# A change to a kernel

A Trainium2 kernel in raw Bass. Each change is traced through the code before it is run; then its result is given, and at the end why.

## The reference

~~~python
import numpy as np
import jax
import jax.numpy as jnp
def _softmax(x, axis=-1):
    return jax.nn.softmax(x, axis=axis)
def _gelu(x):
    return jax.nn.gelu(x, approximate=True)
def _silu(x):
    return jax.nn.silu(x)
def _sigmoid(x):
    return jax.nn.sigmoid(x)
def _layernorm(x, axis=-1, eps=1e-05):
    m = jnp.mean(x, axis=axis, keepdims=True)
    v = jnp.var(x, axis=axis, keepdims=True)
    return (x - m) / jnp.sqrt(v + eps)
def _scatter_add(tgt, idx, src, axis=0):
    return tgt.at[idx].add(src)
def _segment_sum(src, seg, n):
    return jax.ops.segment_sum(src, seg, n)
kernel_name = 'mk_adj_resnorm_d1_adj_r2_bf5a75'
def setup_inputs(seed: int=0):
    np.random.seed(seed)
    _w = jnp.asarray
    def _rec_inputs():
        import jax
        import jax.numpy as jnp
        _gk = jax.random.key(seed)
        x = -0.0002928 + 1 * jax.random.normal(jax.random.fold_in(_gk, 1), (8, 1024, 128), jnp.float32)
        _a = jax.random.bernoulli(jax.random.fold_in(_gk, 2), 0.0078125, (8, 1024, 1024))
        _a = jnp.logical_or(_a, jnp.swapaxes(_a, -1, -2))
        _a = jnp.logical_or(_a, jnp.eye(1024, dtype=bool))
        adj = _a.astype(jnp.int32)
        return (x, adj)
    x, adj = _rec_inputs()
    def _L0_gnn_setup():
        import jax, jax.numpy as jnp
        import numpy as np
        B, N, D_IN, D_OUT, R = (8, 1024, 128, 128, 4)
        key = jax.random.key(seed)
        k1, k2, k3, k4 = jax.random.split(key, 4)
        x = jax.random.normal(k1, (B, N, D_IN), dtype=jnp.float32)
        adj = jnp.zeros((1,), dtype=jnp.float32)
        relation = jax.random.randint(k2, (B, N, N), 0, R + 1, dtype=jnp.int32)
        weight = jax.random.normal(k3, (R, D_IN, D_OUT), dtype=jnp.float32) * 0.05
        bias = jax.random.normal(k4, (D_OUT,), dtype=jnp.float32) * 0.05
        return {'x': x, 'adj': adj, 'relation': relation, 'weight': weight, 'bias': bias}
    _L0_gnn_all = _L0_gnn_setup()
    _L0_gnn_in = {k: v for k, v in _L0_gnn_all.items() if k in ('adj', 'weight', 'bias')}
    del _L0_gnn_all
    return {'x': x, 'adj': adj, 'L0_gnn_adj': _L0_gnn_in['adj'], 'L0_gnn_weight': _L0_gnn_in['weight'], 'L0_gnn_bias': _L0_gnn_in['bias']}
def reference(x, adj, L0_gnn_adj, L0_gnn_weight, L0_gnn_bias):
    import jax
    import jax.numpy as jnp
    def _L0_gnn_ref(x, adj, relation, weight, bias):
        import jax, jax.numpy as jnp
        import numpy as np
        B, N, D_IN, D_OUT, R = (8, 1024, 128, 128, 4)
        rel_ids = jnp.arange(1, weight.shape[0] + 1, dtype=relation.dtype)
        masks = (relation[None] == rel_ids[:, None, None, None]).astype(x.dtype)
        h = jnp.einsum('rbnm,bmd->rbnd', masks, x)
        y = jnp.einsum('rbnd,rdo->bno', h, weight)
        return y + bias
    x = _layernorm(x + _L0_gnn_ref(x, L0_gnn_adj, adj, L0_gnn_weight, L0_gnn_bias), axis=-1)
    return x
_drawn_inputs = setup_inputs
def setup_inputs(seed=0):
    import zlib
    import numpy as np
    out = dict(_drawn_inputs(seed))
    spreads = {}
    factors = {'L0_gnn_bias': 2.706}
    for name, (base, spread) in spreads.items():
        noise = np.random.default_rng([zlib.crc32(name.encode()), seed]).standard_normal(out[name].shape)
        drawn = base * np.exp(spread * noise) if base else spread * noise
        out[name] = jnp.asarray(drawn.astype(out[name].dtype))
    for name, factor in factors.items():
        out[name] = (out[name] * factor).astype(out[name].dtype)
    return out
~~~

## The kernel

This version passes the check below. Parts that the changes do not touch are left out, as marked.

~~~python
from contextlib import ExitStack
import concourse.bass as bass
from concourse import mybir
P = 128
FP32 = mybir.dt.float32
BF16 = mybir.dt.bfloat16
FP16 = mybir.dt.float16
INT32 = mybir.dt.int32
UINT16 = mybir.dt.uint16
FP8 = mybir.dt.float8e4
ALU = mybir.AluOpType
ACT = mybir.ActivationFunctionType
AX = mybir.AxisListType
EPS = 1e-5
LEAST = 2.0 ** -3
MOST = 2.0 ** 15
NEAR = 2.0 ** -12
SLOPE = 4.25 ** 0.5
OFFSET = -SLOPE * (0.5 - NEAR)
MIDDLE = 17.0 / 16.0
class Group:
    def __init__(self, b, first, count, index, place):
        self.b, self.first, self.count, self.index, self.place = b, first, count, index, place
        self.bank = index % 2
        self.units = range(first, first + count)
        self.us = slice(first, first + count)
        self.cols = slice(first * P, (first + count) * P)
class Rows:
    def __init__(self, b, first, count, index):
        self.b, self.first, self.count, self.index = b, first, count, index
        self.units = range(first, first + count)
        self.us = slice(first, first + count)
def adj_resnorm_kernel(nc, x, adj, weight, bias, out):
    B, N, D = x.shape
    R = weight.shape[0]
    J = N // P
    EARLY = 1
    ROOM = 4
    HALF = J // 2
    PAIRS = J // 2
    GU = 4
    FIRST_PACKED = 8
    T_BANKS = 4
    ADJ_SLOTS = 3
    assert J == 8 and R > 1 and B >= 4 and D == P
    def step(b):
        return J
    def rows_of(tensor, b, first, count):
        S = step(b)
        view = tensor[b].rearrange("(k p s) d -> p k s d", p=P, s=S)
        k, s = divmod(first, S)
        if count >= S:
            return view[:, k:k + count // S, :, :]
        return view[:, k, s:s + count, :]
    def units_of(tile, b, first, count):
        part = tile[:, first:first + count, :]
        return part.rearrange("p (k s) d -> p k s d", s=step(b)) if count >= step(b) else part
    def split(b):
        return [(0, 4), (4, 2), (6, 1), (7, 1)] if b == B - 1 else [(0, 4), (4, 4)]
    groups = []
    for b in range(B):
        for place, (first, count) in enumerate(split(b)):
            groups.append(Group(b, first, count, len(groups), place))
    sets = [Rows(b, 0, J, b) for b in range(B - 1)] + [Rows(B - 1, 0, 4, B - 1), Rows(B - 1, 4, 4, B)]
    LAST = len(groups) - 4
    def last_group_of(b):
        return max(g.index for g in groups if g.b == b)
    def group_of(b, u):
        return [g.index for g in groups if g.b == b and u in g.units][0]
    def ends_batch(g):
        return g.index == last_group_of(g.b)
    def unit_no(b, u):
        return J * b + u
    def pair_no(b, k):
        return PAIRS * b + k
    def alone(b, u):
        return b < EARLY
    def packed(b, k):
        return pair_no(b, k) >= FIRST_PACKED
    turns = []
    for b in range(B):
        for u in range(J):
            if packed(b, u // 2) and u % 2 == 0:
                continue
            turns.append(unit_no(b, u))
    def turn_of(b, u):
        return [n for n, v in enumerate(turns) if v >= unit_no(b, u)][0]
    def bank_of(turn):
        return (turn - len(turns)) % T_BANKS
    def loads_of(b, k):
        return 16 * len([c for c in range(b % ADJ_SLOTS, b + 1, ADJ_SLOTS) if not alone(c, 2 * k)])
    def pairs_checked_by(g):
        first = [3, 5, 7, 10]
        if g.index < len(first):
            return first[g.index]
        return min(2 * g.index + 4, PAIRS * B - 2)
    ctx = ExitStack()
    with ctx:
        def sb(name, shape, dt):
            return ctx.enter_context(nc.sbuf_tensor(name, shape, dt))
        def pb(name, shape, dt):
            return ctx.enter_context(nc.psum_tensor(name, shape, dt))
        def sem(name):
            return ctx.enter_context(nc.semaphore(name))
        ident = sb("ident", [P, P], BF16)
        whole_ident = sb("whole_ident", [P, P], FP32)
        ones = sb("ones", [P, 1], FP32)
        row_of_ones = sb("row_of_ones", [1, P], FP32)
        bias_row = sb("bias_row", [1, D], FP32)
        offset = sb("offset", [P, 1], FP32)
        eps = sb("eps", [P, 1], FP32)
        bias_sb = sb("bias_sb", [P, D], FP32)
        w_sb = sb("w_sb", [P, R, D], FP32)
        adj_sb = sb("adj_sb", [P, ADJ_SLOTS, J, N], INT32)
        bytes_of = sb("bytes_of", [P, ROOM, N, 2], FP8)
        mask_t = sb("mask_t", [P, 2, J, N], BF16)
        x_sb = sb("x_sb", [P, B, J, D], FP32)
        x_hi = sb("x_hi", [P, 2, J, D], FP16)
        x_lo = sb("x_lo", [P, 2, J, D], FP16)
        row_max = sb("row_max", [P, B, J], FP32)
        h_all = sb("h_all", [P, R, GU * P], FP32)
        rows = x_sb
        stats = sb("stats", [P, J, 6], FP32)
        moments = sb("moments", [P, B, J, 2], FP32)
        std = sb("std", [P, J], FP32)
        first_guess = sb("first_guess", [P, J], FP32)
        once, twice = (sb(name, [P, J], FP32) for name in ("once", "twice"))
        sixteenth, product, better = (sb(name, [P, J], FP32) for name in ("sixteenth", "product", "better"))
        minus_mean = sb("minus_mean", [P, J], FP32)
        rstd = sb("rstd", [P, B, J], FP32)
# ... lines 131 to 134 left out
        found = sb("found", [P, 1], FP32)
        again = sb("again", [1, 1], INT32)
        ids_t = [pb(f"ids_t{n}", [P, J, P], BF16) for n in range(T_BANKS)]
        h_ps = [pb(f"h_ps{n}", [P, GU * P], FP32) for n in range(2)]
        y_ps = pb("y_ps", [P, GU, D], FP32)
        small = pb("small", [P, 4, J], FP32)
        guess, square, whole, inverse = (small[:, n, :] for n in range(4))
        mean, variance = moments[:, :, :, 0], moments[:, :, :, 1]
        def y_of(g):
            if g.index <= LAST:
                return y_ps
            return ids_t[g.index - LAST][:, :, :].bitcast(FP32).rearrange("p j q -> p (j q)").rearrange("p (n d) -> p n d", d=D)
        s_w = sem("weights_loaded")
        s_bias = sem("bias_loaded")
        s_spread = sem("bias_spread")
        s_biased = sem("bias_ready")
        s_unit = [[sem(f"unit_loaded{b}{u}") if alone(b, u) else None for u in range(J)] for b in range(B)]
        s_x = [sem(f"x_loaded{b}") for b in range(B)]
# ... lines 153 to 157 left out
        s_whole = sem("whole_ident_ready")
        s_const = sem("constants_ready")
        s_still = sem("zeros_ready")
        s_tr = sem("units_transposed")
        s_mask = sem("units_masked")
        s_check = sem("pairs_checked")
        s_hi0, s_lo0 = sem("half_of_first_hi_ready"), sem("half_of_first_lo_ready")
        s_hi = sem("hi_ready")
        s_lo = sem("lo_ready")
        s_rm = sem("row_maxima_ready")
        s_xb = sem("xb_ready")
        s_prod = sem("groups_multiplied")
        s_h = sem("h_copied")
        s_y = sem("groups_projected")
        s_sum = sem("groups_summed")
# ... lines 173 to 177 left out
        s_rstd_last, s_shift_last = sem("last_rstd_ready"), sem("last_shift_ready")
        s_norm = sem("rows_normalised")
        s_aside = sem("last_rows_normalised_by_act")
# ... lines 181 to 183 left out
        s_again = sem("again_ready")
# ... lines 185 to 200 left out
        def second_pass(engine, program):
            engine.wait_ge(s_again, 1)
            with engine.If(engine.value_load(again[0:1, 0:1], min_val=0, max_val=P) > 0):
                engine.drain()
                wait_for_stores(engine)
                engine.sem_inc(s_entered, 1)
                engine.wait_ge(s_entered, 5)
                program(engine)
# ... lines 209 to 282 left out
        def _(sp):
            def load_x(b):
                sp.dma_start(units_of(x_sb[:, b], b, 0, J), rows_of(x, b, 0, J)).then_inc(s_x[b], 16)
            def load_unit(b, u):
                sp.dma_start(adj_sb[:, b, u:u + 1, :], rows_of(adj, b, u, 1)).then_inc(s_unit[b][u], 16)
# ... lines 288 to 291 left out
            def load_adj(b, k):
                slot = b % ADJ_SLOTS
                if b >= ADJ_SLOTS:
                    free(b, k)
                sp.dma_start(units_of(adj_sb[:, slot], b, 2 * k, 2), rows_of(adj, b, 2 * k, 2)).then_inc(s_adj[slot][k], 16)
# ... lines 297 to 300 left out
            for u in range(1, J):
                load_unit(0, u)
                if u == GU:
                    sp.dma_start(w_sb[:, 0, :], weight[0]).then_inc(s_w, 16)
            load_x(1)
            for b in range(EARLY, B):
                for k in range(PAIRS):
                    load_adj(b, k)
                    if k == PAIRS - 1 and b + 1 < B:
                        load_x(b + 1)
            for r in sets:
                sp.wait_ge(s_norm, r.index + 1)
                if r.index >= B - 2:
                    sp.wait_ge(s_aside, r.index - (B - 3))
                if r.index == B:
                    sp.wait_ge(s_done, 1)
# ... lines 317 to 320 left out
        def _(pool):
# ... lines 322 to 327 left out
            def split_hi(b):
                pool.wait_ge(s_x[b], 16)
                pool.wait_ge(s_prod, last_group_of(b - 2) + 1)
                pool.wait_ge(s_rm, b - 1)
                nc.gpsimd.tensor_copy(x_hi[:, b % 2], x_sb[:, b]).then_inc(s_hi, 1)
            def split_lo(b):
                pool.wait_ge(s_hi, b + 1)
                if b >= 2:
                    pool.wait_ge(s_prod, last_group_of(b - 2) + 1)
                nc.gpsimd.tensor_tensor(x_lo[:, b % 2], x_sb[:, b], x_hi[:, b % 2],
                                        ALU.subtract).then_inc(s_lo, 1)
            def add_bias(b):
                pool.wait_ge(s_lo, b + 1)
                nc.gpsimd.tensor_tensor(x_sb[:, b], x_sb[:, b],
                                        bias_sb[:, :].unsqueeze(1).to_broadcast([P, J, D]),
                                        ALU.add).then_inc(s_xb, 1)
            s_six, s_gg, s_vgg, s_better, s_minus = (sem(n) for n in ("sixteenth_ready", "first_product", "second_product",
                                                                      "factor_ready", "minus_mean_ready"))
            def roots(r):
                slot = r.b
                pool.wait_ge(s_var, r.index + 1)
                nc.gpsimd.tensor_scalar(sixteenth[:, r.us], variance[:, slot, r.us], EPS, -1.0 / 16.0,
                                        ALU.add, ALU.mult).then_inc(s_six, 1)
# ... lines 351 to 367 left out
            def normalise(r, units):
                if r.index == B:
                    pool.wait_ge(s_shift_last, 1)
                else:
                    pool.wait_ge(s_shift, r.index + 1)
                slot = r.b
                for u in units:
                    last = nc.gpsimd.tensor_scalar(rows[:, slot, u, :], rows[:, slot, u, :], rstd[:, slot, u:u + 1],
                                                   shift[:, slot, u:u + 1], ALU.mult, ALU.add)
                last.then_inc(s_norm, 1)
            pool.wait_ge(s_biased, 1)
            add_bias(0)
            for b in range(B - 1):
                if b:
                    split_hi(b + 1)
                split_lo(b + 1)
                add_bias(b + 1)
                if b >= 1:
                    roots(sets[b - 1])
# ... lines 387 to 395 left out
        def _(act):
# ... lines 397 to 413 left out
            def split_hi(b, js, loaded, signal):
                act.wait_ge(loaded, 16)
                nc.scalar.activation(x_hi[:, b % 2, js], x_sb[:, b, js], ACT.Copy).then_inc(signal, 1)
            def copy_h(g):
                act.wait_ge(s_prod, g.index + 1)
                nc.scalar.activation(h_all[:, g.bank, 0:g.count * P], h_ps[g.bank][:, 0:g.count * P], ACT.Copy,
                                     scale=0.5).then_inc(s_h, 1)
            def root(r):
                act.wait_ge(s_var, r.index + 1)
                nc.scalar.activation(std[:, r.us], variance[:, r.b, r.us], ACT.Sqrt, scale=0.25,
                                     bias=eps[:, 0:1]).then_inc(s_std, 1)
            def normalise(r, units):
                if r.index == B:
                    act.wait_ge(s_shift_last, 1)
                else:
                    act.wait_ge(s_shift, r.index + 1)
                for u in units:
                    last = nc.scalar.activation(rows[:, r.b, u, :], rows[:, r.b, u, :], ACT.Identity,
                                                bias=shift[:, r.b, u:u + 1], scale=rstd[:, r.b, u:u + 1])
                return last
            act.dma_start(units_of(x_sb[:, 0], 0, 0, J), rows_of(x, 0, 0, J)).then_inc(s_x[0], 16)
            act.dma_start(bias_row[:, :], bias.rearrange("(a d) -> a d", a=1)).then_inc(s_bias, 16)
            act.preload_act_table(ACT.Sqrt)
            split_hi(0, slice(0, HALF), s_x[0], s_hi0)
            split_hi(0, slice(HALF, J), s_x[0], s_hi)
            act.wait_ge(s_const, 1)
            check(0, 0)
            act.wait_ge(s_spread, 1)
            nc.scalar.activation(bias_sb[:, :], y_ps[:, 0, :], ACT.Copy).then_inc(s_biased, 1)
            check(0, 1)
            check(0, 2)
# ... lines 445 to 449 left out
                        root(sets[g.b - 1])
                    if n == 0 and g.index == 1:
                        split_hi(1, slice(0, J), s_x[1], s_hi)
            a, c, e, d = groups[LAST:]
            full, ra, rb = sets[B - 2:]
            copy_h(groups[LAST - 1])
            for k in (c.first // 2, e.first // 2):
                check(a.b, k)
            copy_h(a)
            root(full)
            normalise(full, full.units[4:5])
            copy_h(c)
            normalise(full, full.units[5:6])
            copy_h(e)
            root(ra)
            normalise(full, full.units[6:7])
            copy_h(d)
            normalise(full, full.units[7:]).then_inc(s_aside, 1)
            root(rb)
            normalise(ra, ra.units[2:]).then_inc(s_aside, 1)
            normalise(rb, rb.units[1:2]).then_inc(s_aside, 1)
            second_pass(act, second_act)
        @block.tensor
        def _(pe):
            def next_bank(turn):
                if turn >= T_BANKS:
                    pe.wait_ge(s_mask, turns[turn - T_BANKS] + 1)
                return ids_t[bank_of(turn)]
            def transpose_unit(b, u):
                slot = b % ADJ_SLOTS
                if alone(b, u):
                    pe.wait_ge(s_unit[b][u], 16)
                else:
                    pe.wait_ge(s_adj[slot][u // 2], loads_of(b, u // 2))
                bank = next_bank(turn_of(b, u))
                words = adj_sb[:, slot, u, :].bitcast(BF16).rearrange("p (k q s t) -> p k s t q", q=P, s=step(b), t=2)
                for j in range(J):
                    last = nc.tensor.transpose(bank[:, j, :], words[:, j // step(b), j % step(b), 0, :], ident[:, :])
                last.then_inc(s_tr, 1)
            def transpose_pair(b, k):
                at = pair_no(b, k)
                pe.wait_ge(s_check, at + 1)
                bank = next_bank(turn_of(b, 2 * k))
                words = bytes_of[:, at % ROOM].bitcast(BF16)[:, :, 0].rearrange("p (k q s) -> p k s q", q=P, s=step(b))
                for j in range(J):
                    last = nc.tensor.transpose(bank[:, j, :], words[:, j // step(b), j % step(b), :], ident[:, :])
                last.then_inc(s_tr, 1)
            def products(g, units, part):
                if part is x_hi:
                    pe.wait_ge(s_mask, unit_no(g.b, units[-1]) + 1)
                    if g.index:
                        pe.wait_ge(s_hi, g.b + 1)
                    if g.index >= 2 and units[0] == g.first:
                        pe.wait_ge(s_h, g.index - 1)
                elif g.index:
                    pe.wait_ge(s_lo, g.b + 1)
                to = slice((units[0] - g.first) * P, (units[-1] + 1 - g.first) * P)
                cols = slice(units[0] * P, (units[-1] + 1) * P)
                for j in range(J):
                    if g.index == 0 and units[0] == 0 and j % HALF == 0:
                        pe.wait_ge(((s_hi0, s_hi) if part is x_hi else (s_lo0, s_lo))[j // HALF], 1)
                    last = nc.tensor.matmul(h_ps[g.bank][:, to], part[:, g.b % 2, j, :], mask_t[:, g.b % 2, j, cols],
                                            start=(j == 0 and part is x_hi), stop=(j == J - 1 and part is x_lo))
                if part is x_lo and units[-1] == g.units[-1]:
                    last.then_inc(s_prod, 1)
            def project(g):
                pe.wait_ge(s_h, g.index + 1)
                if g.index == 0:
                    pe.wait_ge(s_w, 16)
                    pe.wait_ge(s_biased, 1)
                elif g.index <= LAST:
                    pe.wait_ge(s_sum, g.index)
                for n in range(g.count):
                    last = nc.tensor.matmul(y_of(g)[:, n, :], h_all[:, g.bank, n * P:(n + 1) * P], w_sb[:, 0, :],
                                            start=g.index < len(groups) - 1, stop=True)
                last.then_inc(s_y, 1)
            def add_x(g):
                pe.wait_ge(s_whole, 1)
                pe.wait_ge(s_xb, g.b + 1)
                nc.tensor.matmul(y_of(g)[:, 0, :], whole_ident[:, :], x_sb[:, g.b, g.first, :], start=True, stop=False)
            def idle_turns(n, count=GU):
                for _ in range(n):
                    nc.tensor.matmul(h_ps[1][:, 0:count * P], mask_t[:, 1, 0, 0:P], mask_t[:, 1, 0, 0:count * P],
                                     start=True, stop=True)
            pe.wait_ge(s_still, 1)
            idle_turns(9)
            pe.wait_ge(s_ident, 1)
# ... lines 537 to 554 left out
            def step_by_two(g, units, b, k):
                if packed(b, k):
                    transpose_pair(b, k)
                    for part in (x_hi, x_lo):
                        products(g, units, part)
                elif (b, k) == (1, 0):
                    products(g, units, x_hi)
                    transpose_unit(b, 2 * k)
                    products(g, units, x_lo)
                    transpose_unit(b, 2 * k + 1)
                else:
                    transpose_unit(b, 2 * k)
                    products(g, units, x_hi)
                    transpose_unit(b, 2 * k + 1)
                    products(g, units, x_lo)
            for g in groups[1:LAST + 1]:
                n = groups[g.index + 1]
                step_by_two(g, g.units[:2], g.b, g.units[2] // 2)
                project(groups[g.index - 1])
                step_by_two(g, g.units[2:], n.b, n.first // 2)
            a, c, e, d = groups[LAST:]
            transpose_pair(e.b, e.first // 2)
            products(c, c.units, x_hi)
            project(a)
            products(c, c.units, x_lo)
            products(e, e.units, x_hi)
            products(e, e.units, x_lo)
            project(c)
            products(d, d.units, x_hi)
            products(d, d.units, x_lo)
            project(e)
            add_x(d)
            project(d)
            pe.wait_ge(s_found, 1)
            nc.tensor.matmul(ids_t[0][0:1, 0, 0:2].bitcast(FP32), found[:, :], ones[:, :],
                             start=True, stop=True).then_inc(s_count, 1)
            second_pass(pe, second_pe)
        @block.vector
        def _(dve):
# ... lines 594 to 596 left out
            def row_maxima(b):
                dve.wait_ge(s_hi, b + 1)
                nc.vector.tensor_reduce(row_max[:, b, :], x_hi[:, b % 2], AX.X, ALU.max,
                                        apply_absolute_value=True).then_inc(s_rm, 1)
            def mask_unit(b, u):
                turn = turn_of(b, u)
                dve.wait_ge(s_tr, turn + 1)
                if b >= 2:
                    dve.wait_ge(s_prod, group_of(b - 2, u) + 1)
                bit = 8 * (u % 2) if packed(b, u // 2) else 0
                nc.vector.tensor_scalar(mask_t[:, b % 2, :, u * P:(u + 1) * P].bitcast(UINT16),
                                        ids_t[bank_of(turn)][:, :, :].bitcast(UINT16), 1 << bit, 14 - bit,
                                        ALU.bitwise_and, ALU.logical_shift_left).then_inc(s_mask, 1)
            def sum_rows(g):
                dve.wait_ge(s_y, g.index + 1)
                dve.wait_ge(s_xb, g.b + 1)
                nc.vector.tensor_tensor(rows[:, g.b, g.us, :], y_of(g)[:, 0:g.count, :],
                                        x_sb[:, g.b, g.us, :], ALU.add).then_inc(s_sum, 1)
            def statistics(g):
                dve.wait_ge(s_sum, g.index + 1)
                for u in g.units:
                    last = nc.vector.bn_stats(stats[:, u, :], rows[:, g.b, u, :])
                last.then_inc(s_st, 1)
            def statistics_of_sum(g):
                dve.wait_ge(s_y, g.index + 1)
                nc.vector.bn_stats(stats[:, g.first, :], y_of(g)[:, 0, :]).then_inc(s_st, 1)
            def combine(r, g, units):
                dve.wait_ge(s_st, g.index + 1)
                for u in units:
                    last = nc.vector.bn_aggr(moments[:, r.b, u, :], stats[:, u, :])
                if units[-1] == r.units[-1]:
                    last.then_inc(s_var, 1)
            def offer_guess(r):
                dve.wait_ge(s_std, r.index + 1)
                if r.index:
                    dve.wait_ge(s_rstd, r.index)
                nc.vector.reciprocal(first_guess[:, r.us], std[:, r.us]).then_inc(s_guess, 1)
            def invert(r):
                dve.wait_ge(s_std, r.index + 1)
                nc.vector.reciprocal(guess[:, r.us], std[:, r.us]).then_inc(s_n[0], 1)
            def times_guess(r):
                dve.wait_ge(s_n[0], 1)
                nc.vector.scalar_tensor_tensor(out=once[:, r.us], in0=variance[:, r.b, r.us], scalar=EPS,
                                               in1=guess[:, r.us], op0=ALU.add, op1=ALU.mult).then_inc(s_n[1], 1)
            def times_guess_again(r):
                dve.wait_ge(s_n[1], 1)
                nc.vector.scalar_tensor_tensor(out=twice[:, r.us], in0=once[:, r.us], scalar=-1.0 / 16.0,
                                               in1=guess[:, r.us], op0=ALU.mult, op1=ALU.mult).then_inc(s_n[2], 1)
            def better_guess(r):
                dve.wait_ge(s_n[2], 1)
                nc.vector.scalar_tensor_tensor(out=rstd[:, r.b, r.us], in0=twice[:, r.us], scalar=0.75,
                                               in1=guess[:, r.us], op0=ALU.add, op1=ALU.mult).then_inc(s_rstd_last, 1)
            def shift_last(r):
                dve.wait_ge(s_rstd_last, 1)
                nc.vector.scalar_tensor_tensor(out=shift[:, r.b, r.us], in0=mean[:, r.b, r.us], scalar=-1.0,
                                               in1=rstd[:, r.b, r.us], op0=ALU.mult, op1=ALU.mult).then_inc(s_shift_last, 1)
            def normalise(r, u, source):
                dve.wait_ge(s_rstd_last, 1)
                return nc.vector.tensor_scalar(rows[:, r.b, u, :], source, mean[:, r.b, u:u + 1], rstd[:, r.b, u:u + 1],
                                               ALU.subtract, ALU.mult)
            def split_lo(b, js, hi, lo):
                dve.wait_ge(hi, 1)
                nc.vector.tensor_tensor(x_lo[:, b % 2, js], x_sb[:, b, js], x_hi[:, b % 2, js],
                                        ALU.subtract).then_inc(lo, 1)
            def find_far():
                dve.wait_ge(s_rm, B)
                nc.vector.tensor_reduce(odd[:, 0:1], row_max[:, :, :], AX.XY, ALU.max).then_inc(s_odd, 1)
                nc.vector.tensor_reduce(odd[:, 1:2], row_max[:, :, :], AX.XY, ALU.min).then_inc(s_odd, 1)
                dve.wait_ge(s_odd, 2)
                nc.vector.tensor_scalar(high[:, :], odd[:, 0:1], MOST, None, ALU.is_ge).then_inc(s_far, 1)
                nc.vector.tensor_scalar(low[:, :], odd[:, 1:2], LEAST, None, ALU.is_lt).then_inc(s_far, 1)
            def find():
                dve.wait_ge(s_check, B * PAIRS)
                nc.vector.tensor_reduce(odd[:, 2:3], squares[:, :], AX.X, ALU.max).then_inc(s_odd, 1)
                dve.wait_ge(s_odd, 3)
                nc.vector.tensor_scalar(wrong[:, :], odd[:, 2:3], 2.0 * N * MIDDLE + 4.0, None, ALU.is_gt).then_inc(s_wrong, 1)
                dve.wait_ge(s_far, 2)
                dve.wait_ge(s_wrong, 1)
                nc.vector.tensor_scalar(found[:, :], wrong[:, :], high[:, 0:1], low[:, 0:1], ALU.max,
                                        ALU.max).then_inc(s_found, 1)
            nc.vector.memset(mask_t[:, 1, 0, 0:GU * P], 0.0).then_inc(s_still, 1)
            nc.vector.memset(eps[:, :], EPS / 4.0)
            nc.vector.memset(ones[:, :], 1.0)
            nc.vector.memset(row_of_ones[:, :], 1.0)
            nc.vector.memset(offset[:, :], OFFSET).then_inc(s_const, 1)
            mask_unit(0, 0)
            split_lo(0, slice(0, HALF), s_hi0, s_lo0)
            split_lo(0, slice(HALF, J), s_hi, s_lo)
            for u in range(1, GU + 2):
                mask_unit(0, u)
            row_maxima(0)
            for g in groups[1:LAST + 1]:
                n = groups[g.index + 1]
                q = groups[g.index - 1]
                mask_unit(g.b, g.units[2])
                mask_unit(g.b, g.units[3])
                if g.place == 0:
                    row_maxima(g.b)
                elif g.b:
                    offer_guess(sets[g.b - 1])
                if g.index == LAST:
                    find_far()
                sum_rows(q)
                mask_unit(n.b, n.units[0])
                mask_unit(n.b, n.units[1])
                statistics(q)
                if ends_batch(q):
                    combine(sets[q.b], q, sets[q.b].units)
            a, c, e, d = groups[LAST:]
            r, ra, rb = sets[B - 2:]
            mask_unit(e.b, e.first)
            mask_unit(d.b, d.first)
            offer_guess(r)
            sum_rows(a)
            statistics(a)
            combine(ra, a, ra.units)
            find()
            sum_rows(c)
            offer_guess(ra)
            statistics(c)
# ... lines 717 to 719 left out
            combine(rb, e, e.units)
            statistics_of_sum(d)
            combine(rb, d, d.units)
            for part in (invert, times_guess, times_guess_again, better_guess, shift_last):
                part(rb)
            normalise(rb, e.first, rows[:, rb.b, e.first, :])
            normalise(rb, d.first, y_of(d)[:, 0, :]).then_inc(s_done, 1)
            dve.wait_ge(s_count, 1)
            nc.vector.tensor_copy(again[:, :], ids_t[0][0:1, 0, 0:2].bitcast(FP32)).then_inc(s_again, 1)
            second_pass(dve, second_dve)
def kernel(x, adj, L0_gnn_adj, L0_gnn_weight, L0_gnn_bias):
    import numpy as np
# ... lines 732 to 736 left out
    args = [nc.dram_tensor(name, a.shape, mybir.dt.from_np(a.dtype), kind="ExternalInput").ap()
            for name, a in arrays.items()]
    out = nc.dram_tensor("out", arrays["x"].shape, FP32, kind="ExternalOutput").ap()
# ... lines 740 to 742 left out
~~~

## The check

Each version is built for the chip and then run in the instruction-level simulator with its race detector on. The run must end, and the outputs must be finite and agree with the reference within bounds. A version can fail by a data race, a semaphore race, a deadlock, NaN or inf, wrong values, a read of memory that it has not written, or a refusal by the build. The simulator fills memory that was never written with NaN and refuses most reads of bytes that still belong to an earlier tile.

## Change 1, to the kernel above

~~~diff
--- before.py
+++ after.py
@@ -18,6 +18,8 @@
 SLOPE = 4.25 ** 0.5
 OFFSET = -SLOPE * (0.5 - NEAR)
 MIDDLE = 17.0 / 16.0
+HIGH_SLOPE = 2.0 / 255.05
+HIGH_OFFSET = -HIGH_SLOPE * (0x3838 + 1.2)
 class Group:
     def __init__(self, b, first, count, index, place):
         self.b, self.first, self.count, self.index, self.place = b, first, count, index, place
@@ -42,7 +44,7 @@
     FIRST_PACKED = 8
     T_BANKS = 4
     ADJ_SLOTS = 3
-    assert J == 8 and R > 1 and B >= 4 and D == P
+    assert J == 8 and 1 < R <= 4 and B >= 4 and D == P
     def step(b):
         return J
     def rows_of(tensor, b, first, count):
@@ -56,13 +58,13 @@
         part = tile[:, first:first + count, :]
         return part.rearrange("p (k s) d -> p k s d", s=step(b)) if count >= step(b) else part
     def split(b):
-        return [(0, 4), (4, 2), (6, 1), (7, 1)] if b == B - 1 else [(0, 4), (4, 4)]
+        return [(0, 2), (2, 2), (4, 2), (6, 1), (7, 1)] if b == B - 1 else [(0, 4), (4, 4)]
     groups = []
     for b in range(B):
         for place, (first, count) in enumerate(split(b)):
             groups.append(Group(b, first, count, len(groups), place))
     sets = [Rows(b, 0, J, b) for b in range(B - 1)] + [Rows(B - 1, 0, 4, B - 1), Rows(B - 1, 4, 4, B)]
-    LAST = len(groups) - 4
+    LAST = len(groups) - 5
     def last_group_of(b):
         return max(g.index for g in groups if g.b == b)
     def group_of(b, u):
@@ -89,8 +91,9 @@
         return (turn - len(turns)) % T_BANKS
     def loads_of(b, k):
         return 16 * len([c for c in range(b % ADJ_SLOTS, b + 1, ADJ_SLOTS) if not alone(c, 2 * k)])
+    Z_TURNS = [5, 7]
     def pairs_checked_by(g):
-        first = [3, 5, 7, 10]
+        first = [3, 5, 8, 10]
         if g.index < len(first):
             return first[g.index]
         return min(2 * g.index + 4, PAIRS * B - 2)
@@ -108,6 +111,7 @@
         row_of_ones = sb("row_of_ones", [1, P], FP32)
         bias_row = sb("bias_row", [1, D], FP32)
         offset = sb("offset", [P, 1], FP32)
+        high_offset = sb("high_offset", [P, 1], FP32)
         eps = sb("eps", [P, 1], FP32)
         bias_sb = sb("bias_sb", [P, D], FP32)
         w_sb = sb("w_sb", [P, R, D], FP32)
@@ -117,13 +121,17 @@
         x_sb = sb("x_sb", [P, B, J, D], FP32)
         x_hi = sb("x_hi", [P, 2, J, D], FP16)
         x_lo = sb("x_lo", [P, 2, J, D], FP16)
+        z_hi = sb("z_hi", [P, J, D], FP16)
+        z_lo = sb("z_lo", [P, J, D], FP16)
         row_max = sb("row_max", [P, B, J], FP32)
-        h_all = sb("h_all", [P, R, GU * P], FP32)
+        h_all = sb("h_all", [P, 4, GU * P], FP32)
+        x_t = h_all[:, 2:4, :]
         rows = x_sb
         stats = sb("stats", [P, J, 6], FP32)
         moments = sb("moments", [P, B, J, 2], FP32)
         std = sb("std", [P, J], FP32)
         first_guess = sb("first_guess", [P, J], FP32)
+        last_guess = sb("last_guess", [P, J], FP32)
         once, twice = (sb(name, [P, J], FP32) for name in ("once", "twice"))
         sixteenth, product, better = (sb(name, [P, J], FP32) for name in ("sixteenth", "product", "better"))
         minus_mean = sb("minus_mean", [P, J], FP32)
@@ -137,13 +145,19 @@
         ids_t = [pb(f"ids_t{n}", [P, J, P], BF16) for n in range(T_BANKS)]
         h_ps = [pb(f"h_ps{n}", [P, GU * P], FP32) for n in range(2)]
         y_ps = pb("y_ps", [P, GU, D], FP32)
-        small = pb("small", [P, 4, J], FP32)
-        guess, square, whole, inverse = (small[:, n, :] for n in range(4))
+        spare = pb("spare", [P, GU, D], FP32)
+        guess, square, whole, inverse = (spare[:, 0, n * J:(n + 1) * J] for n in range(4))
         mean, variance = moments[:, :, :, 0], moments[:, :, :, 1]
         def y_of(g):
-            if g.index <= LAST:
+            if g.index < LAST:
                 return y_ps
-            return ids_t[g.index - LAST][:, :, :].bitcast(FP32).rearrange("p j q -> p (j q)").rearrange("p (n d) -> p n d", d=D)
+            if g.place < 2:
+                return h_ps[g.place][:, :].rearrange("p (n d) -> p n d", d=D)
+            if g.place == 2:
+                return y_ps
+            if g.place == 3:
+                return ids_t[0][:, :, :].bitcast(FP32).rearrange("p j q -> p (j q)").rearrange("p (n d) -> p n d", d=D)
+            return spare
         s_w = sem("weights_loaded")
         s_bias = sem("bias_loaded")
         s_spread = sem("bias_spread")
@@ -165,6 +179,10 @@
         s_hi = sem("hi_ready")
         s_lo = sem("lo_ready")
         s_rm = sem("row_maxima_ready")
+        s_turned, s_kept = sem("halves_of_last_x_transposed"), sem("halves_of_last_x_t_kept")
+        s_z, s_zh, s_zl = sem("halves_of_z_ready"), sem("halves_of_z_hi_ready"), sem("halves_of_z_lo_ready")
+        s_zm = sem("row_maxima_of_z_ready")
+        s_high = sem("second_units_masked_by_act")
         s_xb = sem("xb_ready")
         s_prod = sem("groups_multiplied")
         s_h = sem("h_copied")
@@ -306,8 +324,10 @@
             for b in range(EARLY, B):
                 for k in range(PAIRS):
                     load_adj(b, k)
-                    if k == PAIRS - 1 and b + 1 < B:
+                    if k == PAIRS - 1 and b + 1 < B - 1:
                         load_x(b + 1)
+                    if k == PAIRS - 1 and b == EARLY:
+                        load_x(B - 1)
             for r in sets:
                 sp.wait_ge(s_norm, r.index + 1)
                 if r.index >= B - 2:
@@ -337,7 +357,10 @@
                 nc.gpsimd.tensor_tensor(x_lo[:, b % 2], x_sb[:, b], x_hi[:, b % 2],
                                         ALU.subtract).then_inc(s_lo, 1)
             def add_bias(b):
-                pool.wait_ge(s_lo, b + 1)
+                if b == B - 1:
+                    pool.wait_ge(s_turned, 2)
+                else:
+                    pool.wait_ge(s_lo, b + 1)
                 nc.gpsimd.tensor_tensor(x_sb[:, b], x_sb[:, b],
                                         bias_sb[:, :].unsqueeze(1).to_broadcast([P, J, D]),
                                         ALU.add).then_inc(s_xb, 1)
@@ -378,9 +401,10 @@
             pool.wait_ge(s_biased, 1)
             add_bias(0)
             for b in range(B - 1):
-                if b:
-                    split_hi(b + 1)
-                split_lo(b + 1)
+                if b + 1 < B - 1:
+                    if b:
+                        split_hi(b + 1)
+                    split_lo(b + 1)
                 add_bias(b + 1)
                 if b >= 1:
                     roots(sets[b - 1])
@@ -431,6 +455,16 @@
                     last = nc.scalar.activation(rows[:, r.b, u, :], rows[:, r.b, u, :], ACT.Identity,
                                                 bias=shift[:, r.b, u:u + 1], scale=rstd[:, r.b, u:u + 1])
                 return last
+            def split_z(half):
+                act.wait_ge(s_z, half + 1)
+                nc.scalar.activation(z_hi[:, half * HALF:(half + 1) * HALF], spare[:, :, :], ACT.Copy,
+                                     scale=0.5).then_inc(s_zh, 1)
+            def mask_second(u):
+                act.wait_ge(s_tr, turn_of(B - 1, u) + 1)
+                act.wait_ge(s_prod, group_of(B - 3, u) + 1)
+                nc.scalar.activation(mask_t[:, (B - 1) % 2, :, u * P:(u + 1) * P],
+                                     ids_t[bank_of(turn_of(B - 1, u))][:, :, :].bitcast(UINT16), ACT.Relu,
+                                     scale=HIGH_SLOPE, bias=high_offset[:, 0:1]).then_inc(s_high, 1)
             act.dma_start(units_of(x_sb[:, 0], 0, 0, J), rows_of(x, 0, 0, J)).then_inc(s_x[0], 16)
             act.dma_start(bias_row[:, :], bias.rearrange("(a d) -> a d", a=1)).then_inc(s_bias, 16)
             act.preload_act_table(ACT.Sqrt)
@@ -450,21 +484,19 @@
                         root(sets[g.b - 1])
                     if n == 0 and g.index == 1:
                         split_hi(1, slice(0, J), s_x[1], s_hi)
-            a, c, e, d = groups[LAST:]
+                    if n == 0 and g.index in Z_TURNS:
+                        split_z(Z_TURNS.index(g.index))
+            a, a2, c, e, d = groups[LAST:]
             full, ra, rb = sets[B - 2:]
             copy_h(groups[LAST - 1])
             for k in (c.first // 2, e.first // 2):
                 check(a.b, k)
-            copy_h(a)
+            mask_second(c.units[1])
             root(full)
+            mask_second(d.first)
             normalise(full, full.units[4:5])
-            copy_h(c)
-            normalise(full, full.units[5:6])
-            copy_h(e)
             root(ra)
-            normalise(full, full.units[6:7])
-            copy_h(d)
-            normalise(full, full.units[7:]).then_inc(s_aside, 1)
+            normalise(full, full.units[5:]).then_inc(s_aside, 1)
             root(rb)
             normalise(ra, ra.units[2:]).then_inc(s_aside, 1)
             normalise(rb, rb.units[1:2]).then_inc(s_aside, 1)
@@ -490,6 +522,8 @@
                 at = pair_no(b, k)
                 pe.wait_ge(s_check, at + 1)
                 bank = next_bank(turn_of(b, 2 * k))
+                if at == FIRST_PACKED + 1:
+                    pe.wait_ge(s_kept, 2)
                 words = bytes_of[:, at % ROOM].bitcast(BF16)[:, :, 0].rearrange("p (k q s) -> p k s q", q=P, s=step(b))
                 for j in range(J):
                     last = nc.tensor.transpose(bank[:, j, :], words[:, j // step(b), j % step(b), :], ident[:, :])
@@ -517,14 +551,53 @@
                 if g.index == 0:
                     pe.wait_ge(s_w, 16)
                     pe.wait_ge(s_biased, 1)
-                elif g.index <= LAST:
+                else:
                     pe.wait_ge(s_sum, g.index)
                 for n in range(g.count):
                     last = nc.tensor.matmul(y_of(g)[:, n, :], h_all[:, g.bank, n * P:(n + 1) * P], w_sb[:, 0, :],
-                                            start=g.index < len(groups) - 1, stop=True)
+                                            start=True, stop=True)
                 last.then_inc(s_y, 1)
+            def transpose_last_x(half):
+                if half == 0:
+                    pe.wait_ge(s_whole, 1)
+                    pe.wait_ge(s_x[B - 1], 16)
+                    to = spare
+                else:
+                    to = next_bank(turn_of(FIRST_PACKED // PAIRS, 2))
+                    to = to[:, :, :].bitcast(FP32).rearrange("p j q -> p (j q)").rearrange("p (n d) -> p n d", d=D)
+                for n in range(HALF):
+                    last = nc.tensor.matmul(to[:, n, :], x_sb[:, B - 1, half * HALF + n, :], whole_ident[:, :],
+                                            start=True, stop=True)
+                last.then_inc(s_turned, 1)
+            def weigh_last_x(half):
+                pe.wait_ge(s_kept, half + 1)
+                if half:
+                    pe.wait_ge(s_zl, half)
+                for n in range(HALF):
+                    last = nc.tensor.matmul(spare[:, n, :], x_t[:, half, n * P:(n + 1) * P], w_sb[:, 0, :],
+                                            start=True, stop=True)
+                last.then_inc(s_z, 1)
+            def rows_of_unit(g, u):
+                if u == g.first and g.place < 2:
+                    pe.wait_ge(s_h, LAST - 1 + g.place)
+                if u == g.first and g.place == 2:
+                    pe.wait_ge(s_sum, LAST)
+                pe.wait_ge(s_zl, 2)
+                if g.place < 2 or g.place == 2 and u == g.first:
+                    pe.wait_ge(s_mask, unit_no(g.b, u) + 1)
+                elif g.place == 3:
+                    pe.wait_ge(s_mask, unit_no(g.b, u))
+                else:
+                    pe.wait_ge(s_high, 1 if g.place == 2 else 2)
+                for j in range(J):
+                    for part in (z_hi, z_lo):
+                        last = nc.tensor.matmul(y_of(g)[:, u - g.first, :], mask_t[:, g.b % 2, j, u * P:(u + 1) * P],
+                                                part[:, j, :], start=(j == 0 and part is z_hi and g.place < 4),
+                                                stop=(j == J - 1 and part is z_lo))
+                if u == g.units[-1]:
+                    last.then_inc(s_y, 1)
             def add_x(g):
-                pe.wait_ge(s_whole, 1)
+                pe.wait_ge(s_zl, 2)
                 pe.wait_ge(s_xb, g.b + 1)
                 nc.tensor.matmul(y_of(g)[:, 0, :], whole_ident[:, :], x_sb[:, g.b, g.first, :], start=True, stop=False)
             def idle_turns(n, count=GU):
@@ -567,26 +640,31 @@
                     products(g, units, x_hi)
                     transpose_unit(b, 2 * k + 1)
                     products(g, units, x_lo)
-            for g in groups[1:LAST + 1]:
+            for g in groups[1:LAST]:
                 n = groups[g.index + 1]
                 step_by_two(g, g.units[:2], g.b, g.units[2] // 2)
                 project(groups[g.index - 1])
+                if unit_no(n.b, n.first) == 2 * FIRST_PACKED:
+                    transpose_last_x(0)
+                    transpose_last_x(1)
+                if g.index in Z_TURNS:
+                    weigh_last_x(Z_TURNS.index(g.index))
                 step_by_two(g, g.units[2:], n.b, n.first // 2)
-            a, c, e, d = groups[LAST:]
+            a, a2, c, e, d = groups[LAST:]
+            add_x(d)
+            transpose_pair(a2.b, a2.first // 2)
+            project(groups[LAST - 1])
+            for u in a.units:
+                rows_of_unit(a, u)
+            transpose_pair(c.b, c.first // 2)
+            for u in a2.units:
+                rows_of_unit(a2, u)
             transpose_pair(e.b, e.first // 2)
-            products(c, c.units, x_hi)
-            project(a)
-            products(c, c.units, x_lo)
-            products(e, e.units, x_hi)
-            products(e, e.units, x_lo)
-            project(c)
-            products(d, d.units, x_hi)
-            products(d, d.units, x_lo)
-            project(e)
-            add_x(d)
-            project(d)
+            for g in (c, e, d):
+                for u in g.units:
+                    rows_of_unit(g, u)
             pe.wait_ge(s_found, 1)
-            nc.tensor.matmul(ids_t[0][0:1, 0, 0:2].bitcast(FP32), found[:, :], ones[:, :],
+            nc.tensor.matmul(ids_t[1][0:1, 0, 0:2].bitcast(FP32), found[:, :], ones[:, :],
                              start=True, stop=True).then_inc(s_count, 1)
             second_pass(pe, second_pe)
         @block.vector
@@ -598,6 +676,23 @@
                 dve.wait_ge(s_hi, b + 1)
                 nc.vector.tensor_reduce(row_max[:, b, :], x_hi[:, b % 2], AX.X, ALU.max,
                                         apply_absolute_value=True).then_inc(s_rm, 1)
+            def keep_last_x(half):
+                dve.wait_ge(s_turned, half + 1)
+                if half == 0:
+                    source = spare
+                else:
+                    source = ids_t[bank_of(turn_of(FIRST_PACKED // PAIRS, 2))]
+                    source = source[:, :, :].bitcast(FP32).rearrange("p j q -> p (j q)").rearrange("p (n d) -> p n d", d=D)
+                nc.vector.tensor_copy(x_t[:, half, :].rearrange("p (n d) -> p n d", d=D), source[:, :, :]).then_inc(s_kept, 1)
+            def split_z(half):
+                dve.wait_ge(s_zh, half + 1)
+                js = slice(half * HALF, (half + 1) * HALF)
+                nc.vector.scalar_tensor_tensor(out=z_lo[:, js], in0=spare[:, :, :], scalar=0.5, in1=z_hi[:, js],
+                                               op0=ALU.mult, op1=ALU.subtract).then_inc(s_zl, 1)
+            def row_maxima_of_z():
+                dve.wait_ge(s_zh, 2)
+                nc.vector.tensor_reduce(row_max[:, B - 1, :], z_hi[:, :, :], AX.X, ALU.max,
+                                        apply_absolute_value=True).then_inc(s_zm, 1)
             def mask_unit(b, u):
                 turn = turn_of(b, u)
                 dve.wait_ge(s_tr, turn + 1)
@@ -633,19 +728,19 @@
                 nc.vector.reciprocal(first_guess[:, r.us], std[:, r.us]).then_inc(s_guess, 1)
             def invert(r):
                 dve.wait_ge(s_std, r.index + 1)
-                nc.vector.reciprocal(guess[:, r.us], std[:, r.us]).then_inc(s_n[0], 1)
+                nc.vector.reciprocal(last_guess[:, r.us], std[:, r.us]).then_inc(s_n[0], 1)
             def times_guess(r):
                 dve.wait_ge(s_n[0], 1)
                 nc.vector.scalar_tensor_tensor(out=once[:, r.us], in0=variance[:, r.b, r.us], scalar=EPS,
-                                               in1=guess[:, r.us], op0=ALU.add, op1=ALU.mult).then_inc(s_n[1], 1)
+                                               in1=last_guess[:, r.us], op0=ALU.add, op1=ALU.mult).then_inc(s_n[1], 1)
             def times_guess_again(r):
                 dve.wait_ge(s_n[1], 1)
                 nc.vector.scalar_tensor_tensor(out=twice[:, r.us], in0=once[:, r.us], scalar=-1.0 / 16.0,
-                                               in1=guess[:, r.us], op0=ALU.mult, op1=ALU.mult).then_inc(s_n[2], 1)
+                                               in1=last_guess[:, r.us], op0=ALU.mult, op1=ALU.mult).then_inc(s_n[2], 1)
             def better_guess(r):
                 dve.wait_ge(s_n[2], 1)
                 nc.vector.scalar_tensor_tensor(out=rstd[:, r.b, r.us], in0=twice[:, r.us], scalar=0.75,
-                                               in1=guess[:, r.us], op0=ALU.add, op1=ALU.mult).then_inc(s_rstd_last, 1)
+                                               in1=last_guess[:, r.us], op0=ALU.add, op1=ALU.mult).then_inc(s_rstd_last, 1)
             def shift_last(r):
                 dve.wait_ge(s_rstd_last, 1)
                 nc.vector.scalar_tensor_tensor(out=shift[:, r.b, r.us], in0=mean[:, r.b, r.us], scalar=-1.0,
@@ -659,7 +754,8 @@
                 nc.vector.tensor_tensor(x_lo[:, b % 2, js], x_sb[:, b, js], x_hi[:, b % 2, js],
                                         ALU.subtract).then_inc(lo, 1)
             def find_far():
-                dve.wait_ge(s_rm, B)
+                dve.wait_ge(s_rm, B - 1)
+                dve.wait_ge(s_zm, 1)
                 nc.vector.tensor_reduce(odd[:, 0:1], row_max[:, :, :], AX.XY, ALU.max).then_inc(s_odd, 1)
                 nc.vector.tensor_reduce(odd[:, 1:2], row_max[:, :, :], AX.XY, ALU.min).then_inc(s_odd, 1)
                 dve.wait_ge(s_odd, 2)
@@ -678,6 +774,7 @@
             nc.vector.memset(eps[:, :], EPS / 4.0)
             nc.vector.memset(ones[:, :], 1.0)
             nc.vector.memset(row_of_ones[:, :], 1.0)
+            nc.vector.memset(high_offset[:, :], HIGH_OFFSET)
             nc.vector.memset(offset[:, :], OFFSET).then_inc(s_const, 1)
             mask_unit(0, 0)
             split_lo(0, slice(0, HALF), s_hi0, s_lo0)
@@ -685,7 +782,7 @@
             for u in range(1, GU + 2):
                 mask_unit(0, u)
             row_maxima(0)
-            for g in groups[1:LAST + 1]:
+            for g in groups[1:LAST]:
                 n = groups[g.index + 1]
                 q = groups[g.index - 1]
                 mask_unit(g.b, g.units[2])
@@ -694,23 +791,37 @@
                     row_maxima(g.b)
                 elif g.b:
                     offer_guess(sets[g.b - 1])
-                if g.index == LAST:
+                if g.index == LAST - 1:
                     find_far()
                 sum_rows(q)
+                if unit_no(n.b, n.first) == 2 * FIRST_PACKED:
+                    keep_last_x(0)
+                    keep_last_x(1)
                 mask_unit(n.b, n.units[0])
                 mask_unit(n.b, n.units[1])
                 statistics(q)
                 if ends_batch(q):
                     combine(sets[q.b], q, sets[q.b].units)
-            a, c, e, d = groups[LAST:]
+                if g.index in Z_TURNS:
+                    split_z(Z_TURNS.index(g.index))
+                if g.index == Z_TURNS[-1] + 2:
+                    row_maxima_of_z()
+            a, a2, c, e, d = groups[LAST:]
             r, ra, rb = sets[B - 2:]
-            mask_unit(e.b, e.first)
-            mask_unit(d.b, d.first)
-            offer_guess(r)
+            before = groups[LAST - 1]
+            mask_unit(a2.b, a2.units[0])
+            mask_unit(a2.b, a2.units[1])
+            sum_rows(before)
+            statistics(before)
+            combine(r, before, r.units)
+            mask_unit(c.b, c.units[0])
             sum_rows(a)
             statistics(a)
-            combine(ra, a, ra.units)
-            find()
+            offer_guess(r)
+            mask_unit(e.b, e.first)
+            sum_rows(a2)
+            statistics(a2)
+            combine(ra, a2, ra.units)
             sum_rows(c)
             offer_guess(ra)
             statistics(c)
@@ -720,12 +831,13 @@
             combine(rb, e, e.units)
             statistics_of_sum(d)
             combine(rb, d, d.units)
+            find()
             for part in (invert, times_guess, times_guess_again, better_guess, shift_last):
                 part(rb)
             normalise(rb, e.first, rows[:, rb.b, e.first, :])
             normalise(rb, d.first, y_of(d)[:, 0, :]).then_inc(s_done, 1)
             dve.wait_ge(s_count, 1)
-            nc.vector.tensor_copy(again[:, :], ids_t[0][0:1, 0, 0:2].bitcast(FP32)).then_inc(s_again, 1)
+            nc.vector.tensor_copy(again[:, :], ids_t[1][0:1, 0, 0:2].bitcast(FP32)).then_inc(s_again, 1)
             second_pass(dve, second_dve)
 def kernel(x, adj, L0_gnn_adj, L0_gnn_weight, L0_gnn_bias):
     import numpy as np
~~~

### Trace

1. The hunks in order.
 - Constants: `HIGH_SLOPE`, `HIGH_OFFSET`, tile `high_offset` [P,1]. Assertion `1 < R <= 4`.
 - Batch 7 splits into five groups, 14 to 18. `LAST` = 19-5 = 14, as before (18-4).
 - `Z_TURNS` = [5, 7]; `pairs_checked_by` gives 8, not 7, for group 2.
 - Tiles `z_hi`, `z_lo`, `last_guess`; `x_t` = `h_all[:, 2:4]`; PSUM `small` becomes the 2 KiB `spare`.
 - `y_of`: a in h_ps[0], a2 in h_ps[1], c in y_ps, e in ids_t[0], d in spare.
 - Semaphores `s_turned`, `s_kept`, `s_z`, `s_zh`, `s_zl`, `s_zm`, `s_high`.
 - SP: `load_x(7)` follows batch 1. Pool: no split of batch 7; `add_bias(7)` waits for `s_turned`.
 - ACT: `split_z`, `mask_second`; no `copy_h` for the last groups.
 - PE: `transpose_last_x`, `weigh_last_x`, `rows_of_unit`, an early `add_x(d)`, the found count in ids_t[1].
 - DVE: `keep_last_x`, `split_z`, `row_maxima_of_z`, a reordered tail, later `find()`.

2. Space. PSUM is 4 ids_t + 2 h_ps + y_ps + spare = 8 banks of 2 KiB, which is exactly full and legal. SBUF grows by 4096 bytes for z plus 36. The printed large tiles (98304 adj, 8192 bytes, 32768 mask, 32768 x, 8192 splits, 4096 z, 8192 h, 2048 weights) make 194560. The printed small tiles add a few KiB, below about 208 KiB by well over 5 KiB. Lines 131 to 134 are left out, but the growth is small.

3. Turns. Batches 0 and 1 take 16 turns and each later pair one, 40 in all, so bank = turn % 4. Pairs 28 to 31 use banks 0, 1, 2, 3. The PE loop over groups 1 to 13 ends with pair 28. The tail transposes 29, 30 and 31, and `s_tr` reaches 38, 39, 40 in order.

4. Transposing x of batch 7. In trip g=3, n is group 4, unit number 16. Half 0 goes to spare after `s_x[7]`. Half 1 goes to `next_bank(17)`, bank 1, which waits `s_mask` ≥ turns[13]+1 = 14. Could pair 9 overwrite it before the copy? `if at == FIRST_PACKED + 1: pe.wait_ge(s_kept, 2)` stops that. DVE reaches `keep_last_x` after `sum_rows(2)`; PE issued `project(2)` just before the transposes, so no cycle forms. SP meets no wait before `load_x(7)`.

5. Meaning of the products. `matmul(to, x, whole_ident)` gives x transposed; `x_t` as lhsT with `w_sb[:, 0]` gives x·w. Inputs hold only relations 0 and 1, so one weight suffices. Scale 0.5 meets a mask value of 2.0. The high and low fp16 parts keep the accuracy.

6. Spare across turns. Half 0: PE in g=5 waits `s_kept` ≥ 1, increments `s_z`; ACT reads spare and increments `s_zh`; DVE waits for that, reads spare and increments `s_zl`. Half 1 in g=7 waits `s_zl` ≥ 1, hence for both readers. `add_x(d)` waits `s_zl` ≥ 2. Does ACT in trip 5 wait on PE too early? PE's weigh needs `copy_h(4)`, pair 11 and `sum_rows(3)`. The ACT loop head is left out; the printed tail, which starts at `copy_h(groups[LAST - 1])`, fits copying g-1 before the checks of g. Pair 12, needed after the weigh, is the n=0 check of trip 5. No cycle appears on the printed lines.

7. The bias. Removing the batch 7 split removes its waits on `s_prod` and `s_rm`, which protected x_hi and x_lo slots that are no longer written. `add_bias(7)` overwrites x_sb[7] only after both transposes, by `s_turned` ≥ 2, which also carries the DMA completion PE awaited. `add_x(d)` waits `s_xb` ≥ 8.

8. The mask formula. The passing low-bit masks fit squares near 1.0625 rounding to FP8 bytes 0x38 or 0x39. The uint16 values less 0x3838 are 0, 1, 256, 257. Less 1.2, times 2/255.05, Relu gives 0, 0, 1.998, 2.0059. BF16 spacing is 1/128 below 2 and 1/64 above, so both round to 2.0. ScalarE may read any dtype from PSUM. Relu is in every table set, the Trainium skill says. `high_offset` is set before the memset that increments `s_const`.

9. Counts in the tail. DVE masks units 0 to 3 of batch 7 (`s_mask` 60), unit 4 (61) and unit 6 (62). PE waits 57 to 60, then 61, then `unit_no(7,6)` = 62. Units 5 and 7 wait `s_high` 1 and 2. `mask_second` waits `s_prod` 12, and 14 is reached. `s_y` reaches 14 with `project(13)`, then 15 to 19 in order.

10. Bank reuse. Group a waits `s_h` ≥ 13 (copy of 12, h_ps[0]); a2 waits ≥ 14; c waits `s_sum` ≥ 14, after `sum_rows(before)` read y_ps. Group e in ids_t[0] waits `s_mask` 62, past the masks of pair 28. The found count in ids_t[1] follows `s_found`, past masks 2 and 3. Nothing writes spare between `add_x(d)` and d's accumulation, so the written bits stand. Within a, unit 1's start clears bits only after unit 0 is complete.

11. Could the tail deadlock? ACT: checks 30 and 31, `mask_second(5)` (`s_tr` 39), `root(full)` (`s_var` 7), `mask_second(7)` (`s_tr` 40). PE gives 39 after a and 40 after a2, both on DVE masks already issued. DVE gives `s_var` 7 after `sum_rows(before)`. `offer_guess(r)` then feeds Pool, whose shift frees ACT; root(ra) needs `s_var` 8 from a2. This is acyclic; Pool's last lines are left out.

12. Two engines on one bank. DVE `mask_unit(7,4)` and ACT `mask_second(5)` both read ids_t[2] after `s_tr` ≥ 39, and nothing orders them; units 6 and 7 repeat it on ids_t[3]. The Trainium skill (PSUM) counts ScalarE and VectorE reads of one bank and quadrant at once as a collision on the chip. No byte is written, so values cannot depend on order. Whether the detector reports a pair of reads is not settled by the printed lines.

13. Remaining places. `std` is overwritten by root(ra) only after `s_var` 8, which follows `offer_guess(r)` on DVE. `find_far` waits `s_rm` 7 and `s_zm` 1, both reached by trip 13. z maxima near 0.7 lie above 0.125, so the second pass is not expected to start. `last_guess` is written before `s_n[0]`.

14. Weighing. No unordered pair with a write, no wait without its increment and no bad value was found. The riskiest new access is the read pair of step 12, which no line closes; it stays open as a possible bank conflict. The early spare accumulation is closed by `pe.wait_ge(s_zl, 2)`. A pass is the likelier forecast, with a bank conflict as the main alternative.

Verdict before the run: it passes the check (chance of passing: 68 in 100).

### Result

The version failed with a data race.

~~~text
PsumBankConflict: PSUM bank conflict (core 0): DVE READ(ids_t2) and the earlier Activation READ(ids_t2) both use PSUM bank 2, partitions 0-31, and nothing orders them: the earlier instruction is Activation instruction #61 and engine DVE is only synchronized with Activation instructions through #59.
Prior Instruction I-669 : ACT Activation wait:S[groups_multiplied]>=12 out=[dt.bfloat16@mask_t_set+8832:[[16384, 128], [1024, 8], [1, 128]]] in=[dt.uint16@ids_t2_set:[[1024, 128], [1, 1024]], dt.float32@high_offset_set:[[1, 128], [1, 1]], 0.007841599686336012, 0] func=ActivationFunctionType.Relu  update:S[second_units_masked_by_act]++1
Current Instruction I-2452 : DVE TensorScalarPtr wait:S[groups_multiplied]>=12 out=[dt.uint16@mask_t_set+8704:[[16384, 128], [1024, 8], [1, 128]]] in=[dt.uint16@ids_t2_set:[[1024, 128], [1, 1024]], 1, 14] op0=AluOpType.bitwise_and reverse0=False op1=AluOpType.logical_shift_left reverse1=False apply_transpose=False is_tensor_scalar_addr=False is_scalar_tensor_tensor=False is_tensor_tensor_scan=False negate_second_output=False  update:S[units_masked]++1
~~~

## Trying a fix

Step 12 found this. Activation #61 is `mask_second(5)`, reading ids_t2; the DVE read is `mask_unit(7, 4)`, and DVE knows Activation only through #59. A repair must order both read pairs, including units 6 and 7 on ids_t[3]; a `s_mask` wait inside `mask_second` covers both.

~~~diff
--- before.py
+++ after.py
@@ -462,4 +462,5 @@
             def mask_second(u):
                 act.wait_ge(s_tr, turn_of(B - 1, u) + 1)
+                act.wait_ge(s_mask, unit_no(B - 1, HALF) + (u - HALF) // 2 + 1)
                 act.wait_ge(s_prod, group_of(B - 3, u) + 1)
                 nc.scalar.activation(mask_t[:, (B - 1) % 2, :, u * P:(u + 1) * P],
~~~

The waits become `s_mask` 61 for unit 5 and 62 for unit 7, the counts left by DVE's masks of units 4 and 6, so neither bank has unordered readers. The new risk is a cycle: DVE's mask of unit 6 follows `offer_guess(r)`, but that needs `root(full)`, which ACT runs before `mask_second(7)`, and no PE step before transpose 40 needs `s_high`. No cycle is seen. The tail beyond this point has not run, so a later fault may still show. Chance of passing: 82 in 100.

The patched version passed the check.

The pass confirms that the ids_t2 pair is now ordered and that no second fault shows in the tail. The wait cures the fault rather than hiding it, since both DVE reads complete before ACT reads the same bank. Its part for units 6 and 7 was not tested alone, and the patched version was not run on a chip. It gives up the overlap of the two engines' mask reads, and the `s_tr` wait above it is now redundant.

## Why change 1 failed

The deciding rule is on the Trainium skill's PSUM page: two engines must be ordered per bank and quadrant, reads against reads included. Before the change DVE alone masked both units, so its own queue kept the reads apart. On a chip an overlap would raise `PSUM_COLLISION` and mostly give wrong data to the readers. The increment of one transposed pair releases both reads, so they can overlap.

The trace in hindsight. Step 12 found the exact pair and both banks, then went wrong with "No byte is written, so values cannot depend on order". The PSUM page it cites says that colliding reads mostly return wrong data, with ScalarE-read against VectorE-read measured.

It also left open "Whether the detector reports a pair of reads". The check as printed lists a data race and does not say whether a PSUM bank conflict counts as one, but the skill's rule covers reads alike. Comparing `act.wait_ge(s_tr, turn_of(B - 1, u) + 1)` with `dve.wait_ge(s_tr, turn + 1)` showed the same release and no order between them, before any run.

Step 14 then called the pair the riskiest access that "no line closes" and still forecast a pass. A pair that nothing orders and a rule forbids is a finding, not a residual risk.

The deciding counts in steps 3 and 9 hold, and the patched version's waits for 61 and 62 rest on them.

To carry over. When a change gives part of one engine's PSUM reads to another engine, check that ScalarE and VectorE accesses to the same bank and quadrant are ordered by a semaphore on completion, even if both only read.
